# A change to a kernel

A Trainium2 kernel in raw Bass. Each change is traced through the code before it is run; then its result is given, and at the end why.

## The inputs

From the reference program:

~~~python
kernel_name = 'mk_gnn_resnorm_d4_gnn_r8_03eb74'
~~~

The reference program's inputs, by name, type and shape:

~~~text
x: float32 [1250, 1024]
src: int32 [21250]
dst: int32 [21250]
edge_type_8: int32 [21250]
L0_gnn_W: float32 [1024, 1024]
L0_gnn_b: float32 [1024]
L1_gnn_W_self0: float32 [1024, 1024]
L1_gnn_W_neigh0: float32 [1024, 1024]
L1_gnn_b0: float32 [1024]
L1_gnn_W_self1: float32 [1024, 1024]
L1_gnn_W_neigh1: float32 [1024, 1024]
L1_gnn_b1: float32 [1024]
L2_gnn_rms_w: float32 [1024]
L2_gnn_W_down: float32 [1024, 256]
L2_gnn_Wl: float32 [256, 256]
L2_gnn_Wr: float32 [256, 256]
L2_gnn_att: float32 [4, 64]
L2_gnn_W_up: float32 [256, 1024]
L3_gnn_weight: float32 [8, 1024, 1024]
L3_gnn_root: float32 [1024, 1024]
L3_gnn_bias: float32 [1024]
L3_gnn_w_gate: float32 [2048, 1024]
L3_gnn_b_gate: float32 [1024]
~~~

## The kernel

This version passes the check below. Parts that the changes do not touch are left out, as marked.

~~~python
from contextlib import ExitStack
import concourse.bass as bass
from concourse import mybir
F32 = mybir.dt.float32
F32R = mybir.dt.float32r
F16 = mybir.dt.float16
I32 = mybir.dt.int32
ALU = mybir.AluOpType
ACT = mybir.ActivationFunctionType
AX = mybir.AxisListType
N = 1250
D = 1024
NT = 10
EP = 125
ET = 170
NREL = 8
ROWS = [128] * 9 + [98]
HW = [640, 610]
HC = [[(0, 384), (384, 256)], [(0, 384), (384, 226)]]
CH = [(0, 418), (418, 416), (834, 416)]
# ... lines 21 to 25 left out
XS = 1024.0
# ... lines 27 to 32 left out
class Queue:
# ... lines 34 to 36 left out
    def wait(self, tok):
        sem, v = tok
        if v > self.seen.get(sem, 0):
            self.seen[sem] = v
            self.items.append(lambda e: e.wait_ge(sem.h, v))
    def put(self, fn, deps, sem, k):
        last = {}
        for s, v in deps:
            last[s] = max(v, last.get(s, 0))
        for t in last.items():
            self.wait(t)
        if sem is None:
            self.items.append(fn)
            return None
        sem.n += k
        self.items.append(lambda e: fn(e).then_inc(sem.h, k))
        return (sem, sem.n)
# ... lines 54 to 60 stand in the diff
        def sem(name):
# ... lines 62 to 69 stand in the diff
        X1 = dram("X1", (N, D))
        X2 = dram("X2", (N, D))
# ... lines 72 to 77 stand in the diff
        P, V, A, G = sem("P"), sem("V"), sem("A"), sem("G")
        dmas = []
        def dsem(name):
            s = sem(name)
            dmas.append(s)
            return s
        def pe(fn, *deps):
            return PE.put(fn, deps, P, 1)
        def dv(fn, *deps, chain=True):
            if chain:
                DV.wait((V, V.n))
            return DV.put(fn, deps, V, 1)
        def ac(fn, *deps):
            return AC.put(fn, deps, A, 1)
        def pl(fn, *deps):
            return PL.put(fn, deps, G, 1)
        def dma(q, s, o, i, *deps, scattered=False):
            return q.put(lambda e: e.dma_start(o, i, allow_slow_non_contiguous=scattered), deps, s, 16)
        def barrier(also=()):
            for q in (PE, DV, AC, SP):
                for s in (P, V, A, *bar_dmas, *also):
                    q.wait((s, s.n))
        banks = [ctx.enter_context(nc.psum_tensor(f"ps{i}", [128, 512], F32)) for i in range(8)]
        free = [[] for _ in range(8)]
        turn = [0]
        def bank(n=8):
            b = turn[0] % n
            turn[0] += 1
            return b, banks[b]
        def mm(b, ap, pairs, *deps):
            for t in (*free[b], *deps):
                PE.wait(t)
            n = len(pairs)
            for q, (l, r) in enumerate(pairs):
                f = (lambda e, l=l, r=r, q=q: e.matmul(ap, l, r, start=(q == 0), stop=(q == n - 1)))
                tok = PE.put(f, (), P if q == n - 1 else None, 1)
            return tok
        ident = at("ident", [128, 128], F32, 0)
# ... lines 116 to 130 left out
        rw = at("rw", [128, 8], F32, 17.625)
        brel = at("brel", [128, 8], F32, 17.65625)
        bg = at("bg", [128, 8], F32, 17.6875)
# ... lines 134 to 139 left out
        mvb = at("mvb", [128, NT, 2], F32, 18.28125)
        rsd = at("rsd", [128, NT], F32, 18.375)
        vpe = at("vpe", [128, NT], F32, 18.4375)
        nmr = at("nmr", [128, NT], F32, 18.5)
        stb = at("stb", [128, NT, 4, 6], F32, 18.5625)
        O = 19.5
# ... lines 146 to 161 left out
        s_e = dsem("s_e")
        for n, a in enumerate((src, dst, ety)):
            t_e = dma(SP, s_e, ei[:, n, :], a.rearrange("(p t) -> p t", t=ET))
        s_z0 = [dsem(f"s_z0{i}") for i in range(3)]
# ... lines 166 to 168 left out
        s_w0 = dsem("s_w0")
        wt = at("wt", [128, 8, D], F32, O + 40)
# ... lines 171 to 173 left out
        s_bc = dsem("s_bc")
        t_b = dma(SP, s_bc, bc[:, :], b0.rearrange("(a n) -> a n", a=1).broadcast_to([128, D]))
        s_z1 = dsem("s_z1")
# ... lines 177 to 189 left out
        def dedupe(w, t0, n):
            for g in range(t0, t0 + n, 4):
                ts = list(range(g, min(g + 4, t0 + n)))
                b, ps = bank()
                for t in free[b]:
                    PE.wait(t)
# ... lines 196 to 228 left out
        s_t0 = [dsem(f"s_t0{i}") for i in range(3)]
# ... lines 230 to 234 left out
        bar_dmas = []
        yraw = at("yraw", [128, NT, D], F32, O)
        t_ones = dv(lambda e: e.memset(mvb[:, :, :], 1.0), chain=False)
        more = (None for q in range(5) for _ in dedupe(1, 34 * q, 34))
# ... lines 239 to 249 left out
        for _ in more:
# ... lines 251 to 253 left out
        s_sl = [dsem(f"s_sl{i}") for i in range(5)]
# ... lines 255 to 274 left out
        s_bd = dsem("s_bd")
        for k in range(NT):
            t_bd = dma(SP, s_bd, BD[128 * k:128 * k + ROWS[k], :], bp[0:ROWS[k], k, :].bitcast(F32), t_bp)
        pv = psd[:, 0:20].rearrange("p (i c) -> p i c", c=2)
        dv(lambda e: e.tensor_copy(deg[:, 0:9], pv[:, 0:9, 0]), t_d)
        free[bd] = [dv(lambda e: e.tensor_copy(deg[0:98, 9:10], pv[0:98, 9:10, 0]))]
        def rsqrt(y, v, t, deps=()):
# ... lines 282 to 287 left out
        def stats(i, j, v, deps):
            return dv(lambda e: e.bn_stats(stb[0:ROWS[i], i, j, :], v), *deps, chain=False)
        def aggregate(i, n):
            r = ROWS[i]
            return dv(lambda e: e.bn_aggr(mvb[0:r, i, :], stb[0:r, i, 0:n, :].rearrange("p a b -> p (a b)")))
        def rstd(i0, i1):
            dv(lambda e: e.tensor_scalar(out=vpe[:, i0:i1], in0=mvb[:, i0:i1, 1], scalar1=LN_EPS, scalar2=None, op0=ALU.add))
            rsqrt(rsd[:, i0:i1], vpe[:, i0:i1], nmr[:, i0:i1])
            return dv(lambda e: e.scalar_tensor_tensor(out=nmr[:, i0:i1], in0=mvb[:, i0:i1, 0], scalar=-1.0,
                                                       in1=rsd[:, i0:i1], op0=ALU.mult, op1=ALU.mult))
# ... lines 298 to 311 left out
        xT = at("xT", [128, 8, N], F32, O)
        xtl = at("xtl", [128, 8, N], F32R, O)
        xth = at("xth", [128, 8, N], F32R, O + 39.25)
        am = at("am", [128, NT, N], F32R, O + 78.5)
        zt = [at(f"zt{i}", [128, D], F32, kb) for i, kb in enumerate((3, 11.75, O + 128, O + 132))]
        s_xr = [dsem(f"s_xr{i}") for i in range(4)]
        s_xo = [dsem(f"s_xo{i}") for i in range(4)]
        def transpose_rows(i, tile, deps, split):
            r = ROWS[i]
            for h in range(2):
                b, ps = bank()
                for t in (*free[b], *deps):
                    PE.wait(t)
                for m in range(4):
                    k = 4 * h + m
                    f = (lambda e, k=k, m=m, ps=ps: e.transpose(
                        ps[:, 128 * m:128 * m + r], tile[0:r, 128 * k:128 * k + 128], ident[0:r, 0:r]))
                    tok = PE.put(f, (), P if m == 3 else None, 1)
                pv = ps[:, :].rearrange("p (m c) -> p m c", m=4)[:, :, 0:r]
                s = (slice(None), slice(4 * h, 4 * h + 4), slice(128 * i, 128 * i + r))
                if split:
                    t = ac(lambda e, pv=pv, s=s: e.activation(xth[s], pv, ACT.Copy), tok)
                    free[b] = [dv(lambda e, pv=pv, s=s: e.tensor_tensor(xtl[s], pv, xth[s].bitcast(F32), ALU.subtract),
                                  t, chain=False)]
                else:
                    free[b] = [ac(lambda e, pv=pv, s=s: e.activation(xT[s], pv, ACT.Copy), tok)]
            return tok
        def turn_counts(d):
            r = ROWS[d]
            for g in range(3):
                b, ps = bank()
                ks = list(range(4 * g, min(4 * g + 4, NT)))
                for t in free[b]:
                    PE.wait(t)
# ... lines 346 to 410 left out
        s_wp = [dsem(f"s_wp{i}") for i in range(2)]
        s_ho = [dsem(f"s_ho{i}") for i in range(5)]
        s_tx = [dsem(f"s_tx{i}") for i in range(5)]
        wp_used = [[t_bp_read[9], t_bd], [t_bp_read[9], t_bd]]
        wb_used = [[t_bp_read[5], t_bd], [t_bp_read[7], t_bd]]
# ... lines 416 to 465 left out
        for q in (DV, AC, SP):
            for t in (*stores, t_bd):
                q.wait(t)
        t_b = load_bias(bb0, t_x1)
        t_z1 = fill_counts(2)
        s_tr = dsem("s_tr")
# ... lines 472 to 474 left out
        s_em = dsem("s_em")
# ... lines 476 to 503 left out
        s_lt = [dsem(f"s_lt{i}") for i in range(NL)]
# ... lines 505 to 518 left out
        zl = [at(f"zl{i}", [128, D], F32, kb) for i, kb in enumerate(
            (11.75, O + 147.5, O + 151.5, O + 155.5, O + 159.5, O + 179.5, O + 183.5))]
        NZ = len(zl)
        s_zl = [dsem(f"s_zl{i}") for i in range(NZ)]
        s_x2 = [dsem(f"s_x2{i}") for i in range(NZ)]
        t_zl, t_x2, z_rows = {}, {}, {}
# ... lines 525 to 555 left out
        def norm_x2(i, t):
            r, a = ROWS[i], i % NZ
            t_x2[i] = ac(lambda e: e.activation(zl[a][0:r, :], zl[a][0:r, :], ACT.Identity, scale=rsd[0:r, i:i + 1],
                                                bias=nmr[0:r, i:i + 1]), t_rs[i], *t)
            t_st[i] = dma(AC, s_x2[a], X2[128 * i:128 * i + r, :], zl[a][0:r, :], t_x2[i])
# ... lines 561 to 573 stand in the diff
        dma(SP, s_wd, rw[:, :], rmsw.rearrange("(k p) -> p k", p=128), scattered=True)
        dma(SP, s_wd, wd[:, :, :], wdown.rearrange("(k p) n -> p k n", p=128), t_l1)
        dma(SP, s_wd, wlr[:, 0, :, :], wl.rearrange("(k p) n -> p k n", p=128))
        dma(SP, s_wd, wlr[:, 1, :, :], wr.rearrange("(k p) n -> p k n", p=128))
        t_wd = dma(SP, s_wd, atb[:, :],
                   att.rearrange("h d -> (h d)").rearrange("(a n) -> a n", a=1).broadcast_to([128, 256]), t_l1)
        dv(lambda e: e.tensor_tensor(t10[:, :], rsd[:, :], rsd[:, :], ALU.mult))
# ... lines 581 to 590 stand in the diff
                t = dma(SP, s_zl[a], zl[a][0:r, :], ZD[128 * n:128 * n + r, :], t_p, t_st[i], *z_rows[n])
# ... lines 592 to 602 stand in the diff
        t_kept = [t_st[i] for i in range(NT)]
        t_on = dv(lambda e: e.memset(xlx[:, :, :, 64:65], 1.0), t_p, *t_kept)
        s_xl = dsem("s_xl")
        for i in range(NT):
# ... lines 607 to 614 left out
            t0 = dv(lambda e, i=i, r=r, ps=ps: e.tensor_scalar(
# ... lines 616 to 629 left out
        for i0, i1, r in ((0, 9, 128), (9, 10, 98)):
            t_ed = diag_logits(dv, zg, zh, ed, atb, xlx, xrn, i0, i1, r, t_wd)
        s_ed = dsem("s_ed")
        diag = EM.rearrange("a (b h) -> (a b) h", h=4)
        for i in range(NT):
# ... lines 635 to 644 stand in the diff
        used = [[], []]
        LAG = 8
        def put_logits(t):
            PL.put(lambda e: e.indirect_dma_start(
# ... lines 649 to 654 stand in the diff
                tok = PL.put(lambda e, buf=buf, tab=tab, row=row, a=a, m=m, t=t: e.indirect_dma_start(
                    out=buf[a][:, m, :], out_offset=None, in_=tab,
                    in_offset=bass.IndirectOffsetOnAxis(ap=ei[:, row, t:t + 1], axis=0)),
                    (t_xl, *used[a]), s_g[a], 16)
            if m == NB - 1:
                last = logits(gl[a][:, :, :], gr[a][:, :, :],
                              ee[:, t - NB + 1:t + 1, :].rearrange("p m h -> p (m h)"), NB,
                              gl[a][:, :, :], gr[a][:, :, :], tok)
# ... lines 663 to 674 stand in the diff
        NPT = 11
        pt = [at(f"pt{i}", [128, 4, 128], F32, O + 128 + 2 * i) for i in range(NPT)]
        gn = at("gn", [128, NT, 256], F32, O + 160.25)
        gT = at("gT", [128, 2, N], F32, O + 170.25)
        wu = at("wu", [128, 2, D], F32, O + 180.25)
# ... lines 680 to 686 stand in the diff
        pturn = [0]
        parts_of, t_sum, t_gn = {}, {}, {}
# ... lines 689 to 694 left out
        s_nb = [dsem(f"s_nb{i}") for i in range(2)]
# ... lines 696 to 710 left out
        def turn_over(i, h):
            r, s = ROWS[i], (4 * i + h) % 6
            parts_of[i, h] = []
            for g in range(3):
                ks = list(range(4 * g, min(4 * g + 4, NT)))
                b, ps = bank(6)
                for t in (*free[b], t_exp[i, h]):
                    PE.wait(t)
# ... lines 719 to 724 left out
                for kk, rk in ([(ks, 128)] if g < 2 else [(ks[0:1], 128), (ks[1:2], 98)]):
                    m0 = kk[0] - ks[0]
                    pv = ps[0:rk, :].rearrange("p (m c) -> p m c", m=4)[:, m0:m0 + len(kk), 0:r]
# ... lines 728 to 743 left out
        def normalise(i):
            r, a, b = ROWS[i], i % 2, 6 + i % 2
            pv = banks[b][0:r, 0:260].rearrange("p (h c) -> p h c", h=4)
# ... lines 747 to 753 left out
        def turn_back(i):
            r = ROWS[i]
            b, ps = bank(6)
            for t in (*free[b], t_gn[i]):
                PE.wait(t)
            for k in range(2):
                f = (lambda e, k=k: e.transpose(
                    ps[:, 128 * k:128 * k + r], gn[0:r, i, 128 * k:128 * k + 128], ident[0:r, 0:r]))
                tok = PE.put(f, (), P if k == 1 else None, 1)
            free[b] = [ac(lambda e: e.activation(
# ... lines 764 to 769 stand in the diff
        exponentials(0, 1)
        heads = [(i, h) for i in range(NT) for h in range(4)]
        for g, (i, h) in enumerate(heads):
# ... lines 773 to 792 left out
        s_2l = dsem("s_2l")
        t_2l = [dma(SP, s_2l, z3[i][0:ROWS[i], :], X2[128 * i:128 * i + ROWS[i], :], *eb_used[0],
                    *(eb_used[1] if i > 3 else ())) for i in range(NT)][-1]
        bar_dmas = [*s_eb, s_wd]
        barrier()
        mh = at("mh", [128, 8, 640], F32R, O)
        ml = at("ml", [128, 8, 640], F32R, O + 20)
        xh = at("xh", [128, NT, D], F16, O + 40)
        xo = at("xo", [128, NT, D], F16, O + 60)
        a16 = [at(f"a16{i}", [128, NT, 640], F16, O + 80 + 12.5 * i) for i in range(2)]
# ... lines 803 to 851 stand in the diff
                b, ps = bank()
                c = slice(512 * j, 512 * j + 512)
                tok = mm(b, ps[0:r, :], [(gT[:, k, 128 * i:128 * i + r], wu[:, k, c]) for k in range(2)], t_gT, t_wu)
# ... lines 855 to 859 left out
            if i in (4, 9):
                t_rs = rstd(i - 4, i + 1)
                for q in range(i - 4, i + 1):
                    r = ROWS[q]
                    t1 = ac(lambda e, r=r, q=q: e.activation(z3[q][0:r, :], z3[q][0:r, :], ACT.Identity,
                                                             scale=rsd[0:r, q:q + 1], bias=nmr[0:r, q:q + 1]), t_rs)
                    t1 = ac(lambda e, r=r, q=q: e.mul(xh[0:r, q, :], z3[q][0:r, :], XS), t1)
# ... lines 867 to 872 stand in the diff
            t = dv(lambda e: e.tensor_tensor(ml[:, f, o0:o0 + cn], src_ap, mh[:, f, o0:o0 + cn].bitcast(F32),
                                             ALU.subtract), t, chain=False)
# ... lines 875 to 899 stand in the diff
            w_lo(n)
        def add_scaled(rel):
            def evac(o, c, c0, o0, cn, b, ps, tok):
                q = tmp_n[0] % 3
# ... lines 904 to 914 stand in the diff
                                                in_=a16[n % 2][:, :, 0:HW[halves[n][0]]].rearrange("p k d -> p d k"),
                                                axis=AX.X, op=ALU.add), t)
        t_as = total_counts(0, t_cnt)
        for n, (h, rel) in enumerate(halves):
            av = a16[n % 2]
# ... lines 920 to 933 left out
            for o in weigh(h, add_scaled(rel)):
                if n + 1 < len(halves):
                    if o < 5:
                        load_counts(n + 1, 2 * o)
# ... lines 938 to 948 stand in the diff
                for q, x in enumerate((xh, xo)):
                    PE.items.append(lambda e, m=m, i=i, r=r, q=q, x=x: e.matmul(
                        ps[:, 128 * m:128 * m + r], x[0:r, i, 128 * o:128 * o + 128], ident16[0:r, 0:r],
# ... lines 952 to 975 stand in the diff
                bx, px = bank()
                for t in free[bx]:
# ... lines 978 to 984 stand in the diff
                    op1=ALU.add), t, tx, chain=False)
                t3 = dv(lambda e: e.tensor_tensor(zz[q][:, 0:cn], zz[q][:, 0:cn], tmp[q][:, 0:cn], ALU.mult), t1, t2)
# ... lines 987 to 1029 stand in the diff
        @block.sync
        def _(e):
            SP.run(e)
        @block.tensor
        def _(e):
            PE.run(e)
        @block.vector
        def _(e):
            DV.run(e)
        @block.scalar
        def _(e):
            AC.run(e)
        @block.gpsimd
        def _(e):
            PL.run(e)
def diag_logits(dv, zg, zh, ed, atb, xlx, xrn, i0, i1, r, dep):
    for i in range(i0, i1):
        dv(lambda e, i=i: e.tensor_tensor(zg[0:r, i, :].rearrange("p (h d) -> p h d", h=4), xlx[0:r, i, :, 0:64],
                                          xrn[0:r, i, :].rearrange("p (h d) -> p h d", h=4), ALU.add), dep)
        dv(lambda e, i=i: e.scalar_tensor_tensor(out=zh[0:r, i, :], in0=zg[0:r, i, :], scalar=0.2, in1=zg[0:r, i, :],
                                                 op0=ALU.mult, op1=ALU.max))
        dv(lambda e, i=i: e.tensor_tensor(zg[0:r, i, :], zh[0:r, i, :], atb[0:r, :], ALU.mult))
        t = dv(lambda e, i=i: e.tensor_reduce(out=ed[0:r, i, :], in_=zg[0:r, i, :].rearrange("p (h d) -> p h d", h=4),
                                              axis=AX.X, op=ALU.add))
# ... lines 1054 to 1060 stand in the diff
    import concourse.bacc as bacc
    from concourse.bass_utils import run_bass_kernel_spmd
# ... lines 1063 to 1070 stand in the diff
            a = a[0] if len(a) == 1 else a
        a = np.ascontiguousarray(a)
        arrays[f"in_{name}"] = a
        args.append(nc.dram_tensor(f"in_{name}", a.shape, mybir.dt.from_np(a.dtype), kind="ExternalInput").ap())
    args.append(nc.dram_tensor("out_0", (N, D), F32, kind="ExternalOutput").ap())
# ... lines 1076 to 1078 left out
~~~

## The check

Each version is built for the chip and then run in the instruction-level simulator with its race detector on. The run must end, and the outputs must be finite and agree with the reference within bounds. A version can fail by a data race, a semaphore race, a deadlock, NaN or inf, wrong values, a read of memory that it has not written, or a refusal by the build. The simulator fills memory that was never written with NaN and refuses most reads of bytes that still belong to an earlier tile. The race detector takes semaphore waits and drains, with what follows from them, as order. Queue order serves between TensorE's matmuls and transposes, except in the row-tile case below; on another engine it does not order a compute instruction's write after an earlier compute instruction's read, whatever the distance. It also counts as data races, when nothing orders them, two engines on one PSUM bank and 32-partition quadrant, reads included; two matmuls from different row tiles of one tiling mode into one bank and quadrant; and two Pool instructions in which different Q7 cores both read or both write the same 16 partitions, the cores being counted from each operand's start partition. A wait on an engine's compute instruction covers its earlier compute instructions. Most reads of SBUF or PSUM bytes last written under another tensor's name are refused, padding included.

## Change 1, to the kernel above

~~~diff
--- before.py
+++ after.py
@@ -54,7 +54,7 @@
     def run(self, e):
         for f in self.items:
             f(e)
-def program(nc, x, xt, src, dst, ety, w0, b0, ws0, wn0, bb0, ws1, wn1, bb1, rmsw, wdown, wl, wr, att, wup,
+def program(nc, x, xt, src, dst, ety, w0, b0, ws0, wn0, bb0, ws1, wn1, bb1, rmsw, wdown, wl, wr, att, wup, wupt,
             wrel, root, bias, wgate, bgate, out):
     ctx = ExitStack()
     with ctx:
@@ -62,8 +62,8 @@
             return Sem(ctx.enter_context(nc.semaphore(name)))
         def at(name, shape, dt, kb):
             return nc.alloc_sbuf_tensor_at(name, shape, dt, offset=BASE + int(kb * KB))
-        def dram(name, shape):
-            return nc.dram_tensor(name, shape, F32, kind="Internal").ap()
+        def dram(name, shape, dt=F32):
+            return nc.dram_tensor(name, shape, dt, kind="Internal").ap()
         T0 = [dram(f"T0_{i}", (TPAD, N)) for i in range(3)]
         TR = dram("TR", (RPAD, N))
         EM = dram("EM", (TPAD, N * 4))
@@ -72,6 +72,9 @@
         HD = dram("HD", (N, D))
         ZD = dram("ZD", (N, D))
         BD = dram("BD", (N, N))
+        XW = dram("XW", (2, 8, 128, N))
+        WW = dram("WW", (2, 8, 128, 2, 2, 128))
+        GD = dram("GD", (2, 128, 2, 2, 640))
         XL = dram("XL", (N, 256))
         XR = dram("XR", (N, 256))
         PE, DV, AC, PL, SP = Queue(), Queue(), Queue(), Queue(), Queue()
@@ -561,13 +564,14 @@
         t_rs, t_st = {}, {}
         wd = at("wd", [128, 8, 256], F32, O + 127.5)
         wlr = at("wlr", [128, 2, 2, 256], F32, O + 135.5)
-        xd = at("xd", [128, 2, N], F32, O + 40)
+        xd = at("xd", [128, 2, N], F32, O + 94.5)
+        wds = at("wds", [128, 2, 8, 256], F32R, O + 78.5)
         xlx = at("xlx", [128, NT, 4, 65], F32, O + 150)
         xrn = at("xrn", [128, NT, 256], F32, O + 160.25)
         atb = at("atb", [128, 256], F32, O + 171)
-        zg = at("zg", [128, NT, 256], F32, O)
-        zh = at("zh", [128, NT, 256], F32, O + 10)
-        ed = at("ed", [128, NT, 4], F32, O + 20)
+        zg = at("zg", [128, NT, 256], F32, O + 104.5)
+        zh = at("zh", [128, NT, 256], F32, O + 114.5)
+        ed = at("ed", [128, NT, 4], F32, O + 187.5)
         s_wd = dsem("s_wd")
         sage(ws1, wn1, first, turn_h, finish_outer)
         t_l1 = (P, P.n)
@@ -581,10 +585,11 @@
         dv(lambda e: e.tensor_tensor(t10[:, :], t10[:, :], mvb[:, :, 1], ALU.mult))
         dv(lambda e: e.tensor_scalar(out=vpe[:, :], in0=t10[:, :], scalar1=RMS_EPS, scalar2=None, op0=ALU.add))
         t_rms = rsqrt(rms[:, :], vpe[:, :], t10[:, :])
-        t_wd2 = dv(lambda e: e.tensor_tensor(wd[:, :, :], wd[:, :, :], rw[:, :, None].broadcast_to([128, 8, 256]), ALU.mult),
-                   t_wd)
+        t = dv(lambda e: e.tensor_tensor(wd[:, :, :], wd[:, :, :], rw[:, :, None].broadcast_to([128, 8, 256]), ALU.mult), t_wd)
+        t = ac(lambda e: e.activation(wds[:, 0, :, :], wd[:, :, :], ACT.Copy), t)
+        t_wd2 = dv(lambda e: e.tensor_tensor(wds[:, 1, :, :], wd[:, :, :], wds[:, 0, :, :].bitcast(F32), ALU.subtract), t)
         for i in range(NT):
-            t_p = transpose_rows(i, zl[i % NZ], [t_x2[i]], False)
+            t_p = transpose_rows(i, zl[i % NZ], [t_x2[i]], True)
             n = i + NZ
             if n < NT:
                 r, a = ROWS[n], n % NZ
@@ -592,11 +597,13 @@
                 norm_x2(n, (t,))
             if i in (3, 6, 9):
                 c0, cn = CH[i // 3 - 1]
-                t_xt = (A, A.n)
+                t_xt = (V, V.n)
                 for o in range(2):
                     b, ps = bank()
-                    tok = mm(b, ps[:, 0:cn], [(wd[:, k, 128 * o:128 * o + 128], xT[:, k, c0:c0 + cn]) for k in range(8)],
-                             t_wd2, t_xt)
+                    oo = slice(128 * o, 128 * o + 128)
+                    tok = mm(b, ps[:, 0:cn], [p for k in range(8) for p in (
+                        (wds[:, 0, k, oo], xth[:, k, c0:c0 + cn]), (wds[:, 0, k, oo], xtl[:, k, c0:c0 + cn]),
+                        (wds[:, 1, k, oo], xth[:, k, c0:c0 + cn]))], t_wd2, t_xt)
                     free[b] = [ac(lambda e, o=o, c0=c0, cn=cn, ps=ps: e.activation(
                         xd[:, o, c0:c0 + cn], ps[:, 0:cn], ACT.Copy), tok)]
         t_xd = (A, A.n)
@@ -635,10 +642,103 @@
             r = ROWS[i]
             a0 = 128 * i * (N + 1)
             t_dg = dma(AC, s_ed, diag[a0:a0 + (r - 1) * (N + 1) + 1:N + 1, :], ed[0:r, i, :], t_ed, t_em)
+        def weights(tiles, raw, parts, sems, raw_used, parts_used):
+            t_raw, t_hi, t_w = {}, {}, {}
+            def load(n):
+                if n < len(tiles):
+                    t_raw[n] = dma(SP, sems[n % 3], raw[n % 3][:, :, :], tiles[n], *raw_used[n % 3])
+            def hi(n):
+                if n < len(tiles):
+                    t_hi[n] = ac(lambda e: e.activation(parts[n % 3][:, 0, :, :], raw[n % 3][:, :, :], ACT.Copy),
+                                 t_raw[n], *parts_used[n % 3])
+            def lo(n):
+                if n < len(tiles):
+                    t_w[n] = dv(lambda e: e.tensor_tensor(parts[n % 3][:, 1, :, :], raw[n % 3][:, :, :],
+                                                          parts[n % 3][:, 0, :, :].bitcast(F32), ALU.subtract),
+                                t_hi[n], chain=False)
+                    raw_used[n % 3] = [t_w[n]]
+            return load, hi, lo, t_w
+        wraw2 = [at(f"wraw2{i}", [128, 8, 128], F32, O + 172.25 + 4 * i) for i in range(3)]
+        whl2 = [at(f"whl2{i}", [128, 2, 8, 128], F32R, O + 78.5 + 8 * i) for i in range(3)]
+        wut = at("wut", [128, 8, 256], F32, O + 104.5)
+        wus = at("wus", [128, 2, 8, 256], F32R, O + 112.5)
+        ones = at("ones", [128, 128], F32, 0.5)
+        wmean = at("wmean", [128, 256], F32, 15.75)
+        xw_t = [at(f"xw_t{i}", [128, 418], F32, 1 + 1.65625 * i) for i in range(3)]
+        wa_t = at("wa_t", [128, 256], F32, 6)
+        wb_t = [at(f"wb_t{i}", [128, 2, 2, 128], F32R, 11.75 + 2 * i) for i in range(2)]
+        s_xw = [dsem(f"s_xw{i}") for i in range(3)]
+        s_ww = [dsem(f"s_ww{i}") for i in range(2)]
+        s_w2 = [dsem(f"s_w2{i}") for i in range(3)]
+        s_wut = dsem("s_wut")
+        dv(lambda e: e.memset(ones[:, :], 1.0))
+        t_early = [t_ed, (P, P.n), *t_kept]
+        tiles2 = [w[o] for w in (root, wgate[1]) for o in range(8)]
+        whl_used2 = [list(t_early) for _ in range(3)]
+        load2, hi2, lo2, t_w2 = weights(tiles2, wraw2, whl2, s_w2, [t_early] * 3, whl_used2)
+        tt_done = [(s, s.n) for s in (*s_ho, *s_tx)] + t_kept
+        t_wut = dma(SP, s_wut, wut[:, :, :], wupt, *t_early)
+        def meanwhile():
+            b, ps = bank()
+            tok = mm(b, ps[:, 0:256], [(ones[:, :], wut[:, k, :]) for k in range(8)], t_wut, (V, V.n))
+            free[b] = [dv(lambda e, ps=ps: e.tensor_scalar(out=wmean[:, :], in0=ps[:, 0:256], scalar1=1.0 / D, scalar2=None,
+                                                           op0=ALU.mult), tok, *tt_done, chain=False)]
+            t = dv(lambda e: e.tensor_tensor(wut[:, :, :], wut[:, :, :], wmean[:, None, :].broadcast_to([128, 8, 256]),
+                                             ALU.subtract))
+            t = ac(lambda e: e.activation(wus[:, 0, :, :], wut[:, :, :], ACT.Copy), t)
+            t_wus = dv(lambda e: e.tensor_tensor(wus[:, 1, :, :], wut[:, :, :], wus[:, 0, :, :].bitcast(F32), ALU.subtract), t)
+            for n in range(3):
+                load2(n)
+            for n in range(2):
+                hi2(n)
+                lo2(n)
+            xw_used = [tt_done] * 3
+            wa_used = list(tt_done)
+            wb_used = [tt_done] * 2
+            m = 0
+            yield
+            for n in range(16):
+                hi2(n + 2)
+                load2(n + 3)
+                w = whl2[n % 3]
+                b, ps = bank()
+                tok = mm(b, ps[:, 0:256], [p for k in range(8) for p in (
+                    (w[:, 0, k, :], wus[:, 0, k, :]), (w[:, 0, k, :], wus[:, 1, k, :]), (w[:, 1, k, :], wus[:, 0, k, :]))],
+                    t_w2[n], t_wus)
+                free[b] = [ac(lambda e, ps=ps: e.activation(wa_t[:, :], ps[:, 0:256], ACT.Copy), tok, *wa_used)]
+                t_wa = free[b][0]
+                for c0, cn in CH:
+                    a = m % 3
+                    m += 1
+                    b, ps = bank()
+                    tok = mm(b, ps[:, 0:cn], [p for k in range(8) for p in (
+                        (w[:, 0, k, :], xth[:, k, c0:c0 + cn]), (w[:, 0, k, :], xtl[:, k, c0:c0 + cn]),
+                        (w[:, 1, k, :], xth[:, k, c0:c0 + cn]))])
+                    free[b] = [ac(lambda e, ps=ps, a=a, cn=cn: e.activation(xw_t[a][:, 0:cn], ps[:, 0:cn], ACT.Copy),
+                                  tok, *xw_used[a])]
+                    xw_used[a] = [dma(AC, s_xw[a], XW[n // 8, n % 8, :, c0:c0 + cn], xw_t[a][:, 0:cn], free[b][0])]
+                b, ps = bank()
+                for t in (*free[b], t_wa):
+                    PE.wait(t)
+                for g in range(2):
+                    f = (lambda e, g=g, ps=ps: e.transpose(
+                        ps[:, 128 * g:128 * g + 128], wa_t[:, 128 * g:128 * g + 128], ident[:, :]))
+                    tok = PE.put(f, (), P if g else None, 1)
+                wa_used = [tok]
+                whl_used2[n % 3][:] = [tok]
+                a = n % 2
+                pv = ps[:, 0:256].rearrange("p (g c) -> p g c", g=2)
+                t = ac(lambda e, pv=pv, a=a: e.activation(wb_t[a][:, 0, :, :], pv, ACT.Copy), tok, *wb_used[a])
+                t = dv(lambda e, pv=pv, a=a: e.tensor_tensor(wb_t[a][:, 1, :, :], pv, wb_t[a][:, 0, :, :].bitcast(F32),
+                                                             ALU.subtract), t, *wb_used[a], chain=False)
+                free[b] = [t]
+                wb_used[a] = [dma(AC, s_ww[a], WW[n // 8, n % 8], wb_t[a][:, :, :, :].bitcast(F32), t)]
+                lo2(n + 2)
+                yield
         NB = 5
-        gl = [at(f"gl{i}", [EP, NB, 256], F32, O + 40 + 5 * i) for i in range(2)]
-        gr = [at(f"gr{i}", [EP, NB, 256], F32, O + 50 + 5 * i) for i in range(2)]
-        ee = at("ee", [EP, ET, 4], F32, O + 60)
+        gl = [at(f"gl{i}", [EP, NB, 256], F32, O + 129 + 5 * i) for i in range(2)]
+        gr = [at(f"gr{i}", [EP, NB, 256], F32, O + 139 + 5 * i) for i in range(2)]
+        ee = at("ee", [EP, ET, 4], F32, O + 184.5)
         s_g = [dsem(f"s_g{i}") for i in range(2)]
         s_sc = dsem("s_sc")
         t_ee = {}
@@ -649,6 +749,8 @@
                 out=diag, out_offset=bass.IndirectOffsetOnAxis(ap=adr[:, 0, t:t + 1], axis=0),
                 in_=ee[:, t, :], in_offset=None, bounds_check=TPAD * N - 1, oob_is_err=True),
                 (t_ee[t], t_dg, (s_sc, s_sc.n)), s_sc, 16)
+        other = meanwhile()
+        next(other)
         for t in range(ET):
             a, m = (t // NB) % 2, t % NB
             for buf, tab, row in ((gl, XL, 0), (gr, XR, 1)):
@@ -663,12 +765,13 @@
                 used[a] = [last]
                 for q in range(t - NB + 1, t + 1):
                     t_ee[q] = last
+                next(other, None)
             if t >= LAG:
                 put_logits(t - LAG)
         for t in range(ET - LAG, ET):
             put_logits(t)
         t_sc = (s_sc, s_sc.n)
-        bar_dmas = [s_wd, s_xl, s_ed, *s_g]
+        bar_dmas = [s_wd, s_xl, s_ed, *s_g, *s_xw, *s_ww]
         barrier()
         eb = [at(f"eb{i}", [128, N, 4], F32, O + 19.75 * i) for i in range(2)]
         pb = [at(f"pb{i}", [128, N], F32, O + 40 + 4.90625 * i) for i in range(6)]
@@ -680,7 +783,6 @@
         mx = at("mx", [128, 2, 4], F32, O + 69.5)
         rd = at("rd", [128, 2, 4], F32, O + 69.5625)
         s_eb = [dsem(f"s_eb{i}") for i in range(2)]
-        t_wu = dma(SP, s_wd, wu[:, :, :], wup.rearrange("(k p) n -> p k n", p=128))
         t_exp, t_eb, eb_used, t_max = {}, {}, [[], []], {}
         pt_used = [[] for _ in range(NPT)]
         pb_used = [[] for _ in range(6)]
@@ -764,6 +866,7 @@
                 gT[:, :, 128 * i:128 * i + r], ps[:, 0:256].rearrange("p (k c) -> p k c", k=2)[:, :, 0:r], ACT.Copy), tok)]
         load_logits(0)
         load_logits(1)
+        t_wu = dma(SP, s_wd, wu[:, :, :], wup.rearrange("(k p) n -> p k n", p=128), t_sc)
         for h in range(4):
             maxima(0, h)
         exponentials(0, 0)
@@ -803,49 +906,43 @@
         acc = at("acc", [128, 8, N], F32, O + 121)
         wraw = [at(f"wraw{i}", [128, 8, 128], F32, O + 160.25 + 4 * i) for i in range(3)]
         whl = [at(f"whl{i}", [128, 2, 8, 128], F32R, O + (105, 113, 172.25)[i]) for i in range(3)]
-        ar = [at(f"ar{i}", [128, 640], F32, 1 + 2.5 * i) for i in range(4)]
-        asum = at("asum", [128, 640], F32, O + 180.25)
-        ib = at("ib", [128, 640], F32, O + 182.75)
-        tmp = [at(f"tmp{i}", [128, 384], F32, 11 + 1.5 * i) for i in range(3)]
-        s_ar = [dsem(f"s_ar{i}") for i in range(4)]
+        NA = 3
+        ar = [at(f"ar{i}", [128, 640], F32, 1 + 2.5 * i) for i in range(NA)]
+        tmp = [at(f"tmp{i}", [128, 384], F32, 8.5 + 1.5 * i) for i in range(3)]
+        asum = at("asum", [128, 640], F32, 13)
+        ib = at("ib", [128, 640], F32, O + 180.25)
+        rsb = at("rsb", [128, N], F32, O + 182.75)
+        gs = at("gs", [128, 2, 2, 640], F32R, O + 92.5)
+        ws = [at(f"ws{i}", [128, 2, 2, 128], F32R, kb) for i, kb in enumerate((O + 102.5, 15.5, O + 168.25))]
+        s_ws = [dsem(f"s_ws{i}") for i in range(3)]
+        s_gd = dsem("s_gd")
+        s_g2 = dsem("s_g2")
+        s_acc = dsem("s_acc")
+        s_ar = [dsem(f"s_ar{i}") for i in range(NA)]
         s_wq = [dsem(f"s_wq{i}") for i in range(3)]
         s_br = dsem("s_br")
         dma(SP, s_br, brel[:, :], bias.rearrange("(k p) -> p k", p=128), scattered=True)
         t_br = dma(SP, s_br, bg[:, :], bgate.rearrange("(k p) -> p k", p=128), scattered=True)
-        ar_used = [[] for _ in range(4)]
+        ar_used = [[] for _ in range(NA)]
         a_free = [[], []]
-        t_pad = [dv(lambda e, a=a: e.memset(a16[a][:, 9, :], 0.0), chain=False) for a in range(2)][-1]
+        t_pad = [dv(lambda e: e.memset(a16[0][:, 9, :], 0.0), chain=False)]
         halves = [(h, rel) for rel in range(NREL) for h in range(2)]
         def load_counts(n, k):
-            (h, rel), q, rk = halves[n], (NT * n + k) % 4, ROWS[k]
+            (h, rel), q, rk = halves[n], (NT * n + k) % NA, ROWS[k]
             w = HW[h]
             t0 = dma(SP, s_ar[q], ar[q][0:rk, 0:w], TR[rel * N + 128 * k:rel * N + 128 * k + rk, 640 * h:640 * h + w],
                      t_tr, *ar_used[q])
-            t = ac(lambda e: e.activation(a16[n % 2][0:rk, k, 0:w], ar[q][0:rk, 0:w], ACT.Copy), t0, t_pad, *a_free[n % 2])
+            t = ac(lambda e: e.activation(a16[n % 2][0:rk, k, 0:w], ar[q][0:rk, 0:w], ACT.Copy), t0, t_pad[n % 2],
+                   *a_free[n % 2])
             ar_used[q] = [t]
             return t
-        wlist = [wrel[rel, o] for h, rel in halves for o in range(8)]
-        wlist += [w[o] for _ in range(2) for w in (root, wgate[1], wgate[0]) for o in range(8)]
-        t_raw, t_hi, t_w = {}, {}, {}
+        wlist = [wrel[rel, o] for h, rel in halves for o in range(8)] + [wgate[0][o] for _ in range(2) for o in range(8)]
         raw_used = [[], [], []]
         whl_used = [[], [], []]
-        def w_load(n):
-            if n < len(wlist):
-                t_raw[n] = dma(SP, s_wq[n % 3], wraw[n % 3][:, :, :], wlist[n], *raw_used[n % 3])
-        def w_hi(n):
-            if n < len(wlist):
-                t_hi[n] = ac(lambda e: e.activation(whl[n % 3][:, 0, :, :], wraw[n % 3][:, :, :], ACT.Copy),
-                             t_raw[n], *whl_used[n % 3])
-        def w_lo(n):
-            if n < len(wlist):
-                t_w[n] = dv(lambda e: e.tensor_tensor(whl[n % 3][:, 1, :, :], wraw[n % 3][:, :, :],
-                                                      whl[n % 3][:, 0, :, :].bitcast(F32), ALU.subtract),
-                            t_hi[n], chain=False)
-                raw_used[n % 3] = [t_w[n]]
+        w_load, w_hi, w_lo, t_w = weights(wlist, wraw, whl, s_wq, raw_used, whl_used)
+        t_acc0 = dma(SP, s_acc, acc[:, :, :], XW[0].rearrange("o p n -> p o n"))
         for n in range(2):
             w_load(n)
-        ones = at("ones", [128, 128], F32, 0.5)
-        dv(lambda e: e.memset(ones[:, :], 1.0))
         for i in range(NT):
             r = ROWS[i]
             for j in range(2):
@@ -867,6 +964,54 @@
                     t_x3 = dv(lambda e, r=r, q=q: e.scalar_tensor_tensor(
                         out=xo[0:r, q, :], in0=z3[q][0:r, :], scalar=XS, in1=xh[0:r, q, :], op0=ALU.mult,
                         op1=ALU.subtract), t1, chain=False)
+        t_last = (P, P.n)
+        for g in range(3):
+            ks = list(range(4 * g, min(4 * g + 4, NT)))
+            b, ps = bank()
+            for m, i in enumerate(ks):
+                r = ROWS[i]
+                tok = mm(b, ps[:, 128 * m:128 * m + r], [(rsd[0:r, i:i + 1].broadcast_to([r, 128]), ident[0:r, 0:r])], t_rs)
+            w = sum(ROWS[i] for i in ks)
+            free[b] = [ac(lambda e, ps=ps, g=g, w=w: e.activation(rsb[:, 512 * g:512 * g + w], ps[:, 0:w], ACT.Copy), tok)]
+        t_rsb = free[b][0]
+        t_gs = dv(lambda e: e.tensor_tensor(gT[:, :, :], gT[:, :, :], rsb[:, None, :].broadcast_to([128, 2, N]), ALU.mult),
+                  t_rsb, chain=False)
+        t_xs = [pl(lambda e, o=o: e.tensor_tensor(acc[:, o, :], acc[:, o, :], rsb[:, :], ALU.mult), t_acc0, t_rsb)
+                for o in range(8)]
+        ws_n = [0]
+        ws_used = [[], [], [t_last]]
+        def load_ws(p, o):
+            n = ws_n[0] % 3
+            ws_n[0] += 1
+            return n, dma(PL, s_ws[n], ws[n][:, :, :, :], WW[p, o], *ws_used[n])
+        def up(n, o0, cn):
+            return [p for k in range(2) for p in ((ws[n][:, 0, k, :], gs[:, 0, k, o0:o0 + cn]),
+                                                  (ws[n][:, 0, k, :], gs[:, 1, k, o0:o0 + cn]),
+                                                  (ws[n][:, 1, k, :], gs[:, 0, k, o0:o0 + cn]))]
+        t_gd = ()
+        wsq = [load_ws(0, 0), load_ws(0, 1)]
+        for h in range(2):
+            hs = slice(640 * h, 640 * h + HW[h])
+            t = ac(lambda e, hs=hs, h=h: e.activation(gs[:, 0, :, 0:HW[h]], gT[:, :, hs], ACT.Copy), t_gs, (P, P.n), *t_gd)
+            t = dv(lambda e, hs=hs, h=h: e.tensor_tensor(gs[:, 1, :, 0:HW[h]], gT[:, :, hs],
+                                                         gs[:, 0, :, 0:HW[h]].bitcast(F32), ALU.subtract),
+                   t, (P, P.n), *t_gd, chain=False)
+            t_gd = (dma(SP, s_gd, GD[h, :, :, :, 0:HW[h]], gs[:, :, :, 0:HW[h]].bitcast(F32), t),)
+            for o in range(8):
+                n, t_ws = wsq.pop(0)
+                if 8 * h + o + 2 < 16:
+                    wsq.append(load_ws(0, (o + 2) % 8))
+                for o0, cn in HC[h]:
+                    b, ps = bank()
+                    tok = mm(b, ps[:, 0:cn], up(n, o0, cn), t_ws, t)
+                    av = acc[:, o, 640 * h + o0:640 * h + o0 + cn]
+                    free[b] = [dv(lambda e, ps=ps, o=o, cn=cn, av=av: e.scalar_tensor_tensor(
+                        out=av, in0=ps[:, 0:cn], scalar=brel[:, o:o + 1], in1=av, op0=ALU.add, op1=ALU.add),
+                        tok, t_xs[o], t_br, chain=False)]
+                ws_used[n] = [tok]
+        t_init = (P, P.n)
+        a_free[1] = [*t_gd, t_init]
+        t_pad.append(dv(lambda e: e.memset(a16[1][:, 9, :], 0.0), *a_free[1], chain=False))
         t_m = [[], []]
         def split_m(f, c, o0, cn, src_ap, *deps):
             t = ac(lambda e: e.activation(mh[:, f, o0:o0 + cn], src_ap, ACT.Copy), *deps)
@@ -875,25 +1020,27 @@
             t_m[c] = [t]
             return t
         step = [0]
-        def weigh(h, evac, *deps):
+        def weigh(h, evac, more=None, ready=None):
             for o in range(8):
                 n = step[0]
                 step[0] += 1
                 w_hi(n + 2)
-                w_load(n + 3) if n + 3 not in t_raw else None
+                w_load(n + 3)
                 hi, lo = whl[n % 3][:, 0], whl[n % 3][:, 1]
                 for c, (o0, cn) in enumerate(HC[h]):
                     b, ps = bank()
                     tok = mm(b, ps[:, 0:cn], [p for k in range(8) for p in (
                         (hi[:, k, :], mh[:, k, o0:o0 + cn]), (hi[:, k, :], ml[:, k, o0:o0 + cn]),
-                        (lo[:, k, :], mh[:, k, o0:o0 + cn]))], t_w[n], *t_m[c])
+                        (lo[:, k, :], mh[:, k, o0:o0 + cn]))] + (more(o, o0, cn) if more else []), t_w[n], *t_m[c],
+                        *(ready(o) if ready else ()))
                     evac(o, c, 640 * h + o0, o0, cn, b, ps, tok)
                 whl_used[n % 3] = [tok]
                 w_lo(n + 2)
                 yield o
         tmp_n = [0]
         t_acc = {}
-        raw_used[2] = [t_x3]
+        raw_used[2] = [t_gs, t_init]
+        whl_used[2] = [t_gs, *t_gd]
         w_load(2)
         for n in range(2):
             w_hi(n)
@@ -904,11 +1051,7 @@
                 tmp_n[0] += 1
                 t = dv(lambda e: e.tensor_tensor(tmp[q][:, 0:cn], ps[:, 0:cn], ib[:, o0:o0 + cn], ALU.mult), tok, chain=False)
                 free[b] = [t]
-                if rel == 0:
-                    dv(lambda e: e.tensor_scalar(out=acc[:, o, c0:c0 + cn], in0=tmp[q][:, 0:cn], scalar1=brel[:, o:o + 1],
-                                                 scalar2=None, op0=ALU.add), t, t_br, t_x3)
-                else:
-                    dv(lambda e: e.tensor_tensor(acc[:, o, c0:c0 + cn], tmp[q][:, 0:cn], acc[:, o, c0:c0 + cn], ALU.add), t)
+                dv(lambda e: e.tensor_tensor(acc[:, o, c0:c0 + cn], tmp[q][:, 0:cn], acc[:, o, c0:c0 + cn], ALU.add), t)
             return evac
         def total_counts(n, t):
             return dv(lambda e: e.tensor_reduce(out=asum[:, 0:HW[halves[n][0]]],
@@ -938,11 +1081,28 @@
                         t_cnt = load_counts(n + 1, 2 * o + 1)
                     if o == 6:
                         t_as = total_counts(n + 1, t_cnt)
-        zx = at("zx", [128, 8, 640], F32, O + 80)
-        zz = [at(f"zz{i}", [128, 384], F32, 1 + 1.5 * i) for i in range(3)]
-        on = [at(f"on{i}", [128, D], F32, O + 80 + 4 * i) for i in range(5)]
-        s_out = dsem("s_out")
-        t_out = ()
+        gs2 = at("gs2", [128, 2, 2, 640], F32R, O + 92.5)
+        on = [at(f"on{i}", [128, D], F32, O + 80 + 4 * i) for i in range(3)]
+        on_end = [at(f"on_end{i}", [128, D], F32, O + 4 * i) for i in range(5)]
+        zz = [at(f"zz{i}", [128, 384], F32, 13 + 1.5 * i) for i in range(3)]
+        xs = [at(f"xs{i}", [128, 640], F32, 1 + 2.5 * i) for i in range(3)]
+        ws = [at(f"wt{i}", [128, 2, 2, 128], F32R, O + (102.5, 180.25)[i]) for i in range(2)]
+        s_xs = [dsem(f"s_xs{i}") for i in range(3)]
+        s_out = [dsem(f"s_out{i}") for i in range(8)]
+        ws_used = [[(P, P.n), (V, V.n)] for _ in range(2)]
+        xs_used = [[(A, A.n)] for _ in range(3)]
+        gs_used = [(P, P.n)]
+        on_used = [[] for _ in range(3)]
+        gate_n = [0]
+        t_xw = {}
+        def gate_load(h, o):
+            n = gate_n[0]
+            gate_n[0] += 1
+            q, a, w = n % 2, n % 3, HW[h]
+            t0 = dma(PL, s_ws[q], ws[q][:, :, :, :], WW[1, o], *ws_used[q])
+            t1 = dma(SP, s_xs[a], xs[a][:, 0:w], XW[1, o, :, 640 * h:640 * h + w], *xs_used[a])
+            t_xw[h, o] = q, a, t0, pl(lambda e: e.tensor_tensor(xs[a][:, 0:w], xs[a][:, 0:w], rsb[:, 640 * h:640 * h + w],
+                                                               ALU.mult), t1)
         def x_turned(o, tiles, ps):
             for m, i in enumerate(tiles):
                 r = ROWS[i]
@@ -952,24 +1112,14 @@
                         start=(q == 0), stop=(q == 1))) if (m, q) != (len(tiles) - 1, 1) else None
             return PE.put(lambda e: e.matmul(ps[:, 128 * m:128 * m + r], x[0:r, i, 128 * o:128 * o + 128],
                                              ident16[0:r, 0:r], start=False, stop=True), (), P, 1)
+        prior = ()
         for h in range(2):
             tiles = [[5 * h, 5 * h + 1, 5 * h + 2], [5 * h + 3, 5 * h + 4]]
-            for f in range(8):
-                for c, (o0, cn) in enumerate(HC[h]):
-                    b, ps = bank()
-                    for t in free[b]:
-                        PE.wait(t)
-                    tok = x_turned(f, tiles[c], ps)
-                    free[b] = [split_m(f, c, o0, cn, ps[:, 0:cn], tok)]
-            def add_root(o, c, c0, o0, cn, b, ps, tok):
-                free[b] = [dv(lambda e: e.scalar_tensor_tensor(
-                    out=acc[:, o, c0:c0 + cn], in0=ps[:, 0:cn], scalar=1.0 / XS, in1=acc[:, o, c0:c0 + cn],
-                    op0=ALU.mult, op1=ALU.add), tok)]
-                t_acc[o, c] = free[b][0]
-            def keep_zx(o, c, c0, o0, cn, b, ps, tok):
-                free[b] = [dv(lambda e: e.tensor_scalar(
-                    out=zx[:, o, o0:o0 + cn], in0=ps[:, 0:cn], scalar1=1.0 / XS, scalar2=bg[:, o:o + 1],
-                    op0=ALU.mult, op1=ALU.add), tok, *t_out, t_br, chain=False)]
+            t_g2 = dma(PL, s_g2, gs2[:, :, :, 0:HW[h]], GD[h, :, :, :, 0:HW[h]], *gs_used)
+            gate_load(h, 0)
+            gate_load(h, 1)
+            def more(o, o0, cn):
+                return up(t_xw[h, o][0], o0, cn)
             def gate(o, c, c0, o0, cn, b, ps, tok):
                 q = tmp_n[0] % 3
                 tmp_n[0] += 1
@@ -978,7 +1128,12 @@
                     PE.wait(t)
                 tx = x_turned(o, tiles[c], px)
                 t = ac(lambda e: e.activation(tmp[q][:, 0:cn], acc[:, o, c0:c0 + cn], ACT.Tanh), (V, V.n))
-                t1 = dv(lambda e: e.tensor_tensor(zz[q][:, 0:cn], ps[:, 0:cn], zx[:, o, o0:o0 + cn], ALU.add), tok, chain=False)
+                xa = xs[t_xw[h, o][1]]
+                t1 = dv(lambda e: e.scalar_tensor_tensor(
+                    out=zz[q][:, 0:cn], in0=ps[:, 0:cn], scalar=bg[:, o:o + 1], in1=xa[:, o0:o0 + cn], op0=ALU.add,
+                    op1=ALU.add), tok, t_xw[h, o][3], chain=False)
+                xs_used[t_xw[h, o][1]] = [t1]
+                ws_used[t_xw[h, o][0]] = [tok]
                 free[b] = [t1]
                 t2 = dv(lambda e: e.scalar_tensor_tensor(
                     out=tmp[q][:, 0:cn], in0=px[:, 0:cn], scalar=-1.0 / XS, in1=tmp[q][:, 0:cn], op0=ALU.mult,
@@ -987,43 +1142,48 @@
                 free[bx] = [dv(lambda e: e.scalar_tensor_tensor(
                     out=acc[:, o, c0:c0 + cn], in0=px[:, 0:cn], scalar=2.0 / XS, in1=zz[q][:, 0:cn], op0=ALU.mult,
                     op1=ALU.add), t3)]
-            for o in weigh(h, add_root):
-                pass
-            for o in weigh(h, keep_zx):
-                pass
             for f in range(8):
                 for c, (o0, cn) in enumerate(HC[h]):
-                    split_m(f, c, o0, cn, acc[:, f, 640 * h + o0:640 * h + o0 + cn], t_acc[f, c], (P, P.n))
-            for o in weigh(h, gate):
-                pass
+                    split_m(f, c, o0, cn, acc[:, f, 640 * h + o0:640 * h + o0 + cn], (V, V.n), (P, P.n), *prior)
+            for o in weigh(h, gate, more=more, ready=lambda o: (t_xw[h, o][2], t_g2)):
+                if o + 2 < 8:
+                    gate_load(h, o + 2)
+            gs_used = [(P, P.n)]
             t_r = (V, V.n)
-            for m, i in enumerate(range(5 * h, 5 * h + 5)):
-                r = ROWS[i]
-                for j in range(2):
-                    b, ps = bank()
-                    for t in (*free[b], t_r):
-                        PE.wait(t)
-                    for q in range(4):
-                        f = (lambda e, q=q, j=j, ps=ps, i=i, r=r: e.transpose(
-                            ps[0:r, 128 * q:128 * q + 128], acc[:, 4 * j + q, 128 * i:128 * i + r], ident[:, :]))
-                        tok = PE.put(f, (), P if q == 3 else None, 1)
-                    t = ac(lambda e, j=j, ps=ps, r=r, m=m: e.activation(
-                        on[m][0:r, 512 * j:512 * j + 512], ps[0:r, :], ACT.Copy), tok, t_r)
-                    free[b] = [t]
-                    stats(i, j, on[m][0:r, 512 * j:512 * j + 512], (t,))
-                aggregate(i, 2)
-            t_rs = rstd(5 * h, 5 * h + 5)
-            for m, i in enumerate(range(5 * h, 5 * h + 5)):
-                r = ROWS[i]
-                if m % 2:
-                    t = ac(lambda e, r=r, i=i, m=m: e.activation(
-                        on[m][0:r, :], on[m][0:r, :], ACT.Identity, scale=rsd[0:r, i:i + 1], bias=nmr[0:r, i:i + 1]),
-                        t_rs, (A, A.n))
-                else:
-                    t = dv(lambda e, r=r, i=i, m=m: e.tensor_scalar(
-                        out=on[m][0:r, :], in0=on[m][0:r, :], scalar1=mvb[0:r, i, 0:1], scalar2=rsd[0:r, i:i + 1],
-                        op0=ALU.subtract, op1=ALU.mult), (A, A.n), chain=False)
-                t_out = (dma(SP, s_out, out[128 * i:128 * i + r, :], on[m][0:r, :], t),)
+            for batch in ((0, 1, 2), (3, 4)) if h == 0 else ((0, 1, 2, 3, 4),):
+                for m in batch:
+                    i = 5 * h + m
+                    r, to = ROWS[i], on[m % 3] if h == 0 else on_end[m]
+                    for j in range(2):
+                        b, ps = bank()
+                        for t in (*free[b], t_r):
+                            PE.wait(t)
+                        for q in range(4):
+                            f = (lambda e, q=q, j=j, ps=ps, i=i, r=r: e.transpose(
+                                ps[0:r, 128 * q:128 * q + 128], acc[:, 4 * j + q, 128 * i:128 * i + r], ident[:, :]))
+                            tok = PE.put(f, (), P if q == 3 else None, 1)
+                        t = ac(lambda e, j=j, ps=ps, r=r, to=to: e.activation(
+                            to[0:r, 512 * j:512 * j + 512], ps[0:r, :], ACT.Copy), tok, t_r, *(on_used[m % 3] if h == 0 else ()))
+                        free[b] = [t]
+                        stats(i, j, to[0:r, 512 * j:512 * j + 512], (t,))
+                    aggregate(i, 2)
+                t_rs = rstd(5 * h + batch[0], 5 * h + batch[-1] + 1)
+                for m in batch:
+                    i = 5 * h + m
+                    r, to = ROWS[i], on[m % 3] if h == 0 else on_end[m]
+                    if m % 2:
+                        t = ac(lambda e, r=r, i=i, to=to: e.activation(
+                            to[0:r, :], to[0:r, :], ACT.Identity, scale=rsd[0:r, i:i + 1], bias=nmr[0:r, i:i + 1]),
+                            t_rs, (A, A.n))
+                    else:
+                        t = dv(lambda e, r=r, i=i, to=to: e.tensor_scalar(
+                            out=to[0:r, :], in0=to[0:r, :], scalar1=mvb[0:r, i, 0:1], scalar2=rsd[0:r, i:i + 1],
+                            op0=ALU.subtract, op1=ALU.mult), (A, A.n), chain=False)
+                    n = m % 3 if h == 0 else 3 + m
+                    t = dma(SP, s_out[n], out[128 * i:128 * i + r, :], to[0:r, :], t)
+                    if h == 0:
+                        on_used[m % 3] = [t]
+            prior = ()
         for s in dmas:
             SP.wait((s, s.n))
         block = ctx.enter_context(nc.Block())
@@ -1054,7 +1214,7 @@
     return t
 _INS = ["x", "x_t", "src", "dst", "edge_type_8", "L0_gnn_W", "L0_gnn_b", "L1_gnn_W_self0", "L1_gnn_W_neigh0", "L1_gnn_b0",
         "L1_gnn_W_self1", "L1_gnn_W_neigh1", "L1_gnn_b1", "L2_gnn_rms_w", "L2_gnn_W_down", "L2_gnn_Wl", "L2_gnn_Wr",
-        "L2_gnn_att", "L2_gnn_W_up", "L3_gnn_weight", "L3_gnn_root", "L3_gnn_bias", "L3_gnn_w_gate", "L3_gnn_b_gate"]
+        "L2_gnn_att", "L2_gnn_W_up", "W_up_t", "L3_gnn_weight", "L3_gnn_root", "L3_gnn_bias", "L3_gnn_w_gate", "L3_gnn_b_gate"]
 _TILED = ("L1_gnn_W_self0", "L1_gnn_W_neigh0", "L1_gnn_W_self1", "L1_gnn_W_neigh1", "L3_gnn_weight", "L3_gnn_root", "L3_gnn_w_gate")
 def kernel(**inputs):
     import numpy as np
@@ -1063,8 +1223,8 @@
     nc = bacc.Bacc("TRN2", target_bir_lowering=False, num_devices=1)
     arrays, args = {}, []
     for name in _INS:
-        a = np.asarray(inputs["x" if name == "x_t" else name])
-        if name in ("x_t", "L0_gnn_W"):
+        a = np.asarray(inputs[{"x_t": "x", "W_up_t": "L2_gnn_W_up"}.get(name, name)])
+        if name in ("x_t", "L0_gnn_W", "W_up_t"):
             a = a.T.reshape(8, 128, -1).transpose(1, 0, 2)
         if name in _TILED:
             a = a.reshape(-1, 8, 128, 8, 128).transpose(0, 3, 2, 1, 4)
~~~

### Trace

Step 1. Hunks in order.
- Signature, `dram` and new DRAM: `wupt` added; XW, WW and GD are scratch.
- Layer 1 tail: `xd`, `zg`, `zh`, `ed` move; `wds` (F32R) is new; `transpose_rows` now splits into `xth`/`xtl`; the down matmul takes three products per k.
- Logits phase: the `weights` factory, buffers `wraw2`, `whl2`, `wut`, `wus`, `ones`, `wmean`, `xw_t`, `wa_t`, `wb_t`, and the generator `meanwhile`, advanced once before the loop and once per batch; `gl`, `gr`, `ee` move.
- Barrier list gains `s_xw`, `s_ww`; the `wu` load moves and waits `t_sc`.
- Last layer setup: `ar` has 3 slots, `tmp`, `asum`, `ib` move; `rsb`, `gs`, `ws` are new; `acc` is loaded from XW[0].
- An initial pass adds `up(...)` products to `acc`; `gs` is spilled to GD; `a16[1]` is padded later.
- `weigh` gains `more` and `ready`.
- Gate phase: `gs2`, `on`, `on_end`, `zz`, `xs`, rebound `ws`; `zx` and the root passes disappear; outputs go in batches.
- Host: `W_up_t` input.

Step 2. Layer 1 addresses relative to O, in KiB. `xtl` 0 to 39.06, `xth` 39.25 to 78.31, `wds` 78.5 to 94.5, `xd` 94.5 to 104.27, `zg` 104.5 to 114.5, `zh` 114.5 to 124.5, `wd` 127.5 to 135.5. `wds` and `xd` lie in `am` (78.5 to 127.3). Is `am` still read? The write of `wds` follows the DVE multiply, which waits `t_wd`, issued behind `t_l1 = (P, P.n)`. The PE reads are over. The column matmul waits `(V, V.n)`, and each V subtraction waited its ACT copy, so both parts are complete.

Step 3. `meanwhile` buffers. `whl2` 78.5 to 102.5, `wut` 104.5 to 112.5, `wus` 112.5 to 128.5, `gl` 129 to 139, `gr` 139 to 149, `wraw2` 172.25 to 184.25, `ee` 184.5 to 187.16. None of these overlap. Older owners (`wds`, `xd`, `zg`, `zh`, `zl`) are covered by `t_early = [t_ed, (P, P.n), *t_kept]`. The end of `wus` lies on `wd`, whose last reader is the `t_wd2` chain, earlier on V and waited through `t`.

Step 4. Slot rotation, trip n=0: `hi2(2)` reads raw slot 2, loaded before the yield; `load2(3)` refills raw slot 0 after `t_w[0]`. n=1: `hi2(3)` writes parts slot 0 after `whl_used2[0] = [tok]` of n=0, changed in place so the factory sees it. n=15: `hi2(17)` and `load2(18)` are guarded. The generator's 17 yields are consumed by one `next` plus 34 batches, so all 16 tiles are emitted before the barrier. The lambdas bind `ps`, `a`, `cn`, `g`.

Step 5. F32R destinations. `dma(PL, ..., ws..., WW[...])` and the GD load write F32R from F32. The Trainium skill's DMA page treats a float32r destination as a cast, which needs GpSimd issue; both use PL. The stores bitcast to F32 and go out on AC and SP without a cast. This is legal.

Step 6. Removed waits. The `wu` load used to follow the barrier; now `wu` (180.25 to 188.25) covers `ee`, which the scatter DMAs on PL still read. `t_sc` closes that. `t_acc0` loads `acc` (121 to 160.06) after SP's barrier, which waits `s_xw` for XW. The old `t_x3` wait on `acc` is gone; `z3` is defined in omitted lines, though its load waits on `eb_used` suggest the area at O, not `acc`. Nothing printed shows a conflict.

Step 7. Initial pass. `rsb` 182.75 to 187.63 lies on `wu`; its ACT write waits a P token after all up matmuls. `gT` is scaled in place after `t_rsb`. Pool multiplies `acc` by `rsb`, both SBUF, after `t_acc0` and `t_rsb`, and DVE waits `t_xs[o]`. `gs` occupies 92.5 to 102.5; `ws` slots sit at O+102.5, absolute 15.5, and O+168.25. With h=0, `load_ws` takes slots 0, 1, 2, 0 and waits `ws_used[n]`. For h=1 the rewrite of `gs` waits `(P, P.n)` and `t_gd`. These close.

Step 8. After that pass `a_free[1] = [*t_gd, t_init]`, and `a16[1]` (92.5 to 105) overwrites `gs` and `ws[0]`. Counts are loaded there for odd n up to 15. So the bytes of `gs` hold F16 counts when the relation loop ends, which explains the spill to GD.

Step 9. Gate phase. The restore is `t_g2 = dma(PL, s_g2, gs2[:, :, :, 0:HW[h]], GD[h, ...], *gs_used)`, into a tensor allocated as `gs2 = at("gs2", ..., O + 92.5)`. Which tensor do the matmuls read? `more(o, o0, cn)` returns `up(t_xw[h, o][0], o0, cn)`. The body of `up` names `ws[n]` and `gs[:, 0, k, o0:o0 + cn]`, `gs[:, 1, k, ...]`. Both are looked up when `up` is called. `ws` was rebound by `ws = [at(f"wt{i}", ...)]`, so its reads use the new tensors. Is `gs` rebound as well? The printed gate hunk assigns only `gs2`; `gs_used` is another name; the left-out lines are unchanged code from a version that had no `gs` of this kind. So `gs` remains the tensor named "gs".

Step 10. By hand for h=0, o=0, c=0: `ready(0)` waits `t_ws` and `t_g2`. The 24 products on `mh`/`ml` are followed by six from `up(0, 0, 384)`, whose moving operand is `gs[:, 0, 0, 0:384]`, address O+92.5. Those bytes were last written by the DMA under the name "gs2". The values and layout are the expected ones and the wait orders them, so neither a race nor wrong numbers results. The check, however, refuses most reads of bytes last written under another tensor's name. This happens on every schedule at the first gate matmul group.

Step 11. Remaining places. `xs` 1 to 8.5 is filled on SP, scaled on Pool, and read by DVE behind `t_xw[h, o][3]`. `wt1` at O+180.25 lies on `ib`, guarded by `(V, V.n)`. `on` (80 to 92) lies in `a16[0]`, and its writes wait transposes behind `t_r`; slot reuse waits `on_used`. `on_end` (0 to 20) lies on `mh` after its last matmul, since V waited P. With h=1, `gs_used = [(P, P.n)]` orders the second restore. Nothing here fails earlier.

Step 12. Weighing. The certain fault is the stale handle: `up` reads `gs` while the restore wrote `gs2`. Nothing printed gives an earlier race, deadlock or refusal, though some low addresses (0.5, 15.5 to 17.5) rest on omitted allocations. The forecast is a refused read, of memory held under another tensor's name, at the first gate group.

Verdict before the run: it reads memory that it has not written, or goes out of bounds (chance of passing: 6 in 100).

### Result

The version read memory that it had not written, or went out of bounds.

~~~text
RuntimeError: Attempt to read data for sbuf tensor gs_211 (id: 168) accessed memory that's potentially conflicting with
  - gs2_215 (line 64, 
~~~

## Trying a fix

Steps 9 and 10 found it: gs_211 is the tensor that up reads, gs2_215 the restored one; the rest, after "line 64, ", is cut. The repair passes gs2 to up. Rebinding gs would also redirect the initial pass's deferred lambdas. ws is only read eagerly, so its rebinding is safe.

~~~diff
--- before.py
+++ after.py
@@ -985,8 +985,8 @@
             ws_n[0] += 1
             return n, dma(PL, s_ws[n], ws[n][:, :, :, :], WW[p, o], *ws_used[n])
-        def up(n, o0, cn):
-            return [p for k in range(2) for p in ((ws[n][:, 0, k, :], gs[:, 0, k, o0:o0 + cn]),
-                                                  (ws[n][:, 0, k, :], gs[:, 1, k, o0:o0 + cn]),
-                                                  (ws[n][:, 1, k, :], gs[:, 0, k, o0:o0 + cn]))]
+        def up(n, o0, cn, g):
+            return [p for k in range(2) for p in ((ws[n][:, 0, k, :], g[:, 0, k, o0:o0 + cn]),
+                                                  (ws[n][:, 0, k, :], g[:, 1, k, o0:o0 + cn]),
+                                                  (ws[n][:, 1, k, :], g[:, 0, k, o0:o0 + cn]))]
         t_gd = ()
         wsq = [load_ws(0, 0), load_ws(0, 1)]
@@ -1004,5 +1004,5 @@
                 for o0, cn in HC[h]:
                     b, ps = bank()
-                    tok = mm(b, ps[:, 0:cn], up(n, o0, cn), t_ws, t)
+                    tok = mm(b, ps[:, 0:cn], up(n, o0, cn, gs), t_ws, t)
                     av = acc[:, o, 640 * h + o0:640 * h + o0 + cn]
                     free[b] = [dv(lambda e, ps=ps, o=o, cn=cn, av=av: e.scalar_tensor_tensor(
@@ -1120,5 +1120,5 @@
             gate_load(h, 1)
             def more(o, o0, cn):
-                return up(t_xw[h, o][0], o0, cn)
+                return up(t_xw[h, o][0], o0, cn, gs2)
             def gate(o, c, c0, o0, cn, b, ps, tok):
                 q = tmp_n[0] % 3
~~~

The initial pass keeps reading gs under the name that wrote it, and the gate matmuls now read gs2, ordered behind the restore by t_g2. Addresses, waits and counts stay the same, so no space or semaphore total moves. The remaining risk is a second fault in the gate and output code, which the first one hid; its printed slot reuse of wt, xs, zz and on traces clean, so a pass is likely. Chance of passing: 83 in 100.

The patched version passed the check.

The run confirms that the name under which `up` read was the fault, and that the gate and output code holds in this check; the patched version was not run on a chip. The patch only quiets the check: the same bytes are read behind the same wait as before. It gives up no overlap and no part of the change. The printed lines show no other place to mend.

## Why change 1 failed

The rule comes from the check's own text: most reads of SBUF or PSUM bytes last written under another tensor's name are refused, even where the wait and the values are right. By the code, a chip would read the intended, awaited values, so only the checker objects; not run on a chip. Before the change nothing was spilled and restored here: the gate phase kept its extra term in `zx`, written and read under that one name.

The trace in hindsight. Steps 9 and 10 decided it, and their finding holds. Step 10 misnames one token: `ready(0)` returns `t_xw[0, 0][2]`, the load into "wt0", and `t_g2`; `t_ws` belongs to the initial pass. Recounted: `gs` is 10 KiB, `up` gives six products after 24, and the generator's 17 yields fit in 35 advances.

Step 6 guessed where `z3` lies from omitted lines, and step 12 admits that the low addresses rest on omitted allocations. The patched version leaves these places as they are and passed, which settles them as far as the check sees. The trace named no second fault, and the run showed none.

To carry over. When a change writes bytes of a tile through another handle that covers them, as this restore does, check which handle each later reader names, helpers defined earlier included; under this check most readers must use the name that was written last.
